# First version of a hand-synchronised DLRM tower: mixed one-hot and gathered embedding lookup, packed pairwise dots, DRAM re-layout and a three-layer MLP, pipelined over blocks of 256 samples

A Trainium2 kernel in raw Bass, reviewed for correctness before it was run.

## The reference

~~~python
import numpy as np
import jax
import jax.numpy as jnp
def _softmax(x, axis=-1):
    return jax.nn.softmax(x, axis=axis)
def _gelu(x):
    return jax.nn.gelu(x, approximate=True)
def _silu(x):
    return jax.nn.silu(x)
def _sigmoid(x):
    return jax.nn.sigmoid(x)
def _layernorm(x, axis=-1, eps=1e-05):
    m = jnp.mean(x, axis=axis, keepdims=True)
    v = jnp.var(x, axis=axis, keepdims=True)
    return (x - m) / jnp.sqrt(v + eps)
def _scatter_add(tgt, idx, src, axis=0):
    return tgt.at[idx].add(src)
def _segment_sum(src, seg, n):
    return jax.ops.segment_sum(src, seg, n)
kernel_name = 'mk_dlrm_tower_d1_rec_r8_2e50d0'
def setup_inputs(seed: int=0):
    np.random.seed(seed)
    _w = jnp.asarray
    def _rec_inputs():
        import jax
        import jax.numpy as jnp
        _tk = jax.random.key(seed)
        dense_ctx = jax.random.normal(jax.random.fold_in(_tk, 190), (2048, 16), jnp.float32)
        ids = jnp.stack([jax.random.randint(jax.random.fold_in(_tk, 200 + f), (2048,), 0, v, jnp.int32) for f, v in enumerate([1250, 12500, 1000, 1000, 1250, 1250, 1000, 1000, 1000, 125000, 12500, 12500, 1000, 12500, 1250, 12500, 1000, 1250, 1250, 1000, 12500, 1250, 1000, 12500, 1000, 12500, 1000])], axis=1)
        tbl_0 = 0.05 * jax.random.normal(jax.random.fold_in(_tk, 500 + 0), (1250, 128), jnp.float32)
        tbl_1 = 0.05 * jax.random.normal(jax.random.fold_in(_tk, 500 + 1), (12500, 128), jnp.float32)
        tbl_2 = 0.05 * jax.random.normal(jax.random.fold_in(_tk, 500 + 2), (1000, 128), jnp.float32)
        tbl_3 = 0.05 * jax.random.normal(jax.random.fold_in(_tk, 500 + 3), (1000, 128), jnp.float32)
        tbl_4 = 0.05 * jax.random.normal(jax.random.fold_in(_tk, 500 + 4), (1250, 128), jnp.float32)
        tbl_5 = 0.05 * jax.random.normal(jax.random.fold_in(_tk, 500 + 5), (1250, 128), jnp.float32)
        tbl_6 = 0.05 * jax.random.normal(jax.random.fold_in(_tk, 500 + 6), (1000, 128), jnp.float32)
        tbl_7 = 0.05 * jax.random.normal(jax.random.fold_in(_tk, 500 + 7), (1000, 128), jnp.float32)
        tbl_8 = 0.05 * jax.random.normal(jax.random.fold_in(_tk, 500 + 8), (1000, 128), jnp.float32)
        tbl_9 = 0.05 * jax.random.normal(jax.random.fold_in(_tk, 500 + 9), (125000, 128), jnp.float32)
        tbl_10 = 0.05 * jax.random.normal(jax.random.fold_in(_tk, 500 + 10), (12500, 128), jnp.float32)
        tbl_11 = 0.05 * jax.random.normal(jax.random.fold_in(_tk, 500 + 11), (12500, 128), jnp.float32)
        tbl_12 = 0.05 * jax.random.normal(jax.random.fold_in(_tk, 500 + 12), (1000, 128), jnp.float32)
        tbl_13 = 0.05 * jax.random.normal(jax.random.fold_in(_tk, 500 + 13), (12500, 128), jnp.float32)
        tbl_14 = 0.05 * jax.random.normal(jax.random.fold_in(_tk, 500 + 14), (1250, 128), jnp.float32)
        tbl_15 = 0.05 * jax.random.normal(jax.random.fold_in(_tk, 500 + 15), (12500, 128), jnp.float32)
        tbl_16 = 0.05 * jax.random.normal(jax.random.fold_in(_tk, 500 + 16), (1000, 128), jnp.float32)
        tbl_17 = 0.05 * jax.random.normal(jax.random.fold_in(_tk, 500 + 17), (1250, 128), jnp.float32)
        tbl_18 = 0.05 * jax.random.normal(jax.random.fold_in(_tk, 500 + 18), (1250, 128), jnp.float32)
        tbl_19 = 0.05 * jax.random.normal(jax.random.fold_in(_tk, 500 + 19), (1000, 128), jnp.float32)
        tbl_20 = 0.05 * jax.random.normal(jax.random.fold_in(_tk, 500 + 20), (12500, 128), jnp.float32)
        tbl_21 = 0.05 * jax.random.normal(jax.random.fold_in(_tk, 500 + 21), (1250, 128), jnp.float32)
        tbl_22 = 0.05 * jax.random.normal(jax.random.fold_in(_tk, 500 + 22), (1000, 128), jnp.float32)
        tbl_23 = 0.05 * jax.random.normal(jax.random.fold_in(_tk, 500 + 23), (12500, 128), jnp.float32)
        tbl_24 = 0.05 * jax.random.normal(jax.random.fold_in(_tk, 500 + 24), (1000, 128), jnp.float32)
        tbl_25 = 0.05 * jax.random.normal(jax.random.fold_in(_tk, 500 + 25), (12500, 128), jnp.float32)
        tbl_26 = 0.05 * jax.random.normal(jax.random.fold_in(_tk, 500 + 26), (1000, 128), jnp.float32)
        _rk = jax.random.fold_in(_tk, 7)
        W_top1 = 0.0521996 * jax.random.normal(jax.random.fold_in(_tk, 801), (367, 512), jnp.float32)
        W_top2 = 0.0441942 * jax.random.normal(jax.random.fold_in(_tk, 802), (512, 256), jnp.float32)
        W_top3 = 0.0625 * jax.random.normal(jax.random.fold_in(_tk, 803), (256, 1), jnp.float32)
        b_top1 = jnp.zeros((512,), jnp.float32)
        b_top2 = jnp.zeros((256,), jnp.float32)
        return (dense_ctx, ids, tbl_0, tbl_1, tbl_2, tbl_3, tbl_4, tbl_5, tbl_6, tbl_7, tbl_8, tbl_9, tbl_10, tbl_11, tbl_12, tbl_13, tbl_14, tbl_15, tbl_16, tbl_17, tbl_18, tbl_19, tbl_20, tbl_21, tbl_22, tbl_23, tbl_24, tbl_25, tbl_26, W_top1, b_top1, W_top2, b_top2, W_top3)
    dense_ctx, ids, tbl_0, tbl_1, tbl_2, tbl_3, tbl_4, tbl_5, tbl_6, tbl_7, tbl_8, tbl_9, tbl_10, tbl_11, tbl_12, tbl_13, tbl_14, tbl_15, tbl_16, tbl_17, tbl_18, tbl_19, tbl_20, tbl_21, tbl_22, tbl_23, tbl_24, tbl_25, tbl_26, W_top1, b_top1, W_top2, b_top2, W_top3 = _rec_inputs()
    def _L0_rec_setup():
        import jax, jax.numpy as jnp
        import numpy as np
        def _tri_indices(num_feas):
            return np.array([i * num_feas + j for j in range(1, num_feas) for i in range(j)], dtype=np.int32)
        key = jax.random.key(seed)
        batch, num_feas, embed_dim = (2048, 27, 128)
        inputs = jax.random.normal(key, (batch, num_feas, embed_dim), dtype=jnp.float32)
        return {'inputs': inputs, 'num_feas': num_feas}
    _L0_rec_all = _L0_rec_setup()
    _L0_rec_in = {k: v for k, v in _L0_rec_all.items() if k in ()}
    del _L0_rec_all
    return {'dense_ctx': dense_ctx, 'ids': ids, 'tbl_0': tbl_0, 'tbl_1': tbl_1, 'tbl_2': tbl_2, 'tbl_3': tbl_3, 'tbl_4': tbl_4, 'tbl_5': tbl_5, 'tbl_6': tbl_6, 'tbl_7': tbl_7, 'tbl_8': tbl_8, 'tbl_9': tbl_9, 'tbl_10': tbl_10, 'tbl_11': tbl_11, 'tbl_12': tbl_12, 'tbl_13': tbl_13, 'tbl_14': tbl_14, 'tbl_15': tbl_15, 'tbl_16': tbl_16, 'tbl_17': tbl_17, 'tbl_18': tbl_18, 'tbl_19': tbl_19, 'tbl_20': tbl_20, 'tbl_21': tbl_21, 'tbl_22': tbl_22, 'tbl_23': tbl_23, 'tbl_24': tbl_24, 'tbl_25': tbl_25, 'tbl_26': tbl_26, 'W_top1': W_top1, 'b_top1': b_top1, 'W_top2': W_top2, 'b_top2': b_top2, 'W_top3': W_top3}
def reference(dense_ctx, ids, tbl_0, tbl_1, tbl_2, tbl_3, tbl_4, tbl_5, tbl_6, tbl_7, tbl_8, tbl_9, tbl_10, tbl_11, tbl_12, tbl_13, tbl_14, tbl_15, tbl_16, tbl_17, tbl_18, tbl_19, tbl_20, tbl_21, tbl_22, tbl_23, tbl_24, tbl_25, tbl_26, W_top1, b_top1, W_top2, b_top2, W_top3):
    import jax
    import jax.numpy as jnp
    def _L0_rec_ref(inputs, num_feas):
        import jax, jax.numpy as jnp
        import numpy as np
        def _tri_indices(num_feas):
            return np.array([i * num_feas + j for j in range(1, num_feas) for i in range(j)], dtype=np.int32)
        dot = jnp.einsum('bnd,bmd->bnm', inputs, inputs)
        idx = jnp.asarray(_tri_indices(num_feas))
        flat = dot.reshape(inputs.shape[0], num_feas * num_feas)
        return flat[:, idx]
    e = jnp.stack([tbl_0[ids[:, 0]], tbl_1[ids[:, 1]], tbl_2[ids[:, 2]], tbl_3[ids[:, 3]], tbl_4[ids[:, 4]], tbl_5[ids[:, 5]], tbl_6[ids[:, 6]], tbl_7[ids[:, 7]], tbl_8[ids[:, 8]], tbl_9[ids[:, 9]], tbl_10[ids[:, 10]], tbl_11[ids[:, 11]], tbl_12[ids[:, 12]], tbl_13[ids[:, 13]], tbl_14[ids[:, 14]], tbl_15[ids[:, 15]], tbl_16[ids[:, 16]], tbl_17[ids[:, 17]], tbl_18[ids[:, 18]], tbl_19[ids[:, 19]], tbl_20[ids[:, 20]], tbl_21[ids[:, 21]], tbl_22[ids[:, 22]], tbl_23[ids[:, 23]], tbl_24[ids[:, 24]], tbl_25[ids[:, 25]], tbl_26[ids[:, 26]]], axis=1)
    z = _L0_rec_ref(e, 27)
    z = z.reshape(z.shape[0], -1)
    h = jnp.concatenate([z, dense_ctx], axis=1)
    h = jnp.maximum(h @ W_top1 + b_top1, 0.0)
    h = jnp.maximum(h @ W_top2 + b_top2, 0.0)
    y = h @ W_top3
    return y
_drawn_inputs = setup_inputs
def setup_inputs(seed=0):
    import zlib
    import numpy as np
    out = dict(_drawn_inputs(seed))
    spreads = {'b_top1': (0.0, 0.1), 'b_top2': (0.0, 0.1)}
    factors = {}
    for name, (base, spread) in spreads.items():
        noise = np.random.default_rng([zlib.crc32(name.encode()), seed]).standard_normal(out[name].shape)
        drawn = base * np.exp(spread * noise) if base else spread * noise
        out[name] = jnp.asarray(drawn.astype(out[name].dtype))
    for name, factor in factors.items():
        out[name] = (out[name] * factor).astype(out[name].dtype)
    return out
~~~

## The kernel

A first version; none has passed the check yet.

The kernel looks up 27 embeddings per sample, forms all pairwise dot products, appends the dense context and runs the top MLP, with explicit semaphores on every engine. Eight 1000-row tables stay in SBUF as a float32r high part plus a low part and are read by one-hot matmuls; the other 19 are gathered by indirect DMA and transposed on TensorE. Four samples share one 128-column matmul, and the diagonal 27x27 squares go through a DRAM scratch whose stride-28 view yields the 351 pairs as rows for layer 1. Blocks alternate between two buffers, so the MLP of block b-1 and the one-hot lookup of block b+1 overlap the dots of block b.

~~~python
import concourse.bass as bass
from concourse import mybir
from contextlib import ExitStack
P = 128
BATCH, D = 2048, 128
FEATURES = 27
DENSE = 16
SIZES = [1250, 12500, 1000, 1000, 1250, 1250, 1000, 1000, 1000, 125000, 12500, 12500, 1000, 12500, 1250,
         12500, 1000, 1250, 1250, 1000, 12500, 1250, 1000, 12500, 1000, 12500, 1000]
ONEHOT = [2, 3, 6, 7, 8, 12, 16, 19]
GATHERED = [f for f in range(FEATURES) if f not in ONEHOT]
SLOTS = GATHERED + ONEHOT
NG, NO = len(GATHERED), len(ONEHOT)
BLK = 256
BLOCKS = BATCH // BLK
TILES = BLK // P
QUAD = 4
NQ = BLK // QUAD
PAD = P // QUAD
VOCAB = 1000
CHUNKS = 8
VP = VOCAB // CHUNKS
HALF = CHUNKS // 2
GROUPS = [range(a, min(a + 4, NG)) for a in range(0, NG, 4)]
NGR = len(GROUPS)
PAIRS_OH = NO // 2
LEAD_UNITS = PAIRS_OH
BLOCK_UNITS = TILES * NGR + PAIRS_OH
QUADS_BANK = 4
UNIT_BANKS = 2
UNIT_Q = QUADS_BANK * UNIT_BANKS
UNITS = NQ // UNIT_Q
UNITS_TILE = UNITS // TILES
SQ = FEATURES * FEATURES
H1, H2 = 512, 256
M1, M2 = H1 // P, H2 // P
MLP_STEPS = M1 + M2 + 1
STRIDE = FEATURES + 1
KMAX = 13
I_CHUNKS = [(0, 9), (9, 18), (18, 26)]
DENSE_HALF = DENSE // 2
DENSE_AT = 9 * KMAX
FAR_AT = 8 * KMAX
K_ROWS = [DENSE_AT + DENSE_HALF, DENSE_AT + DENSE_HALF, FAR_AT + 13]
def onehot_unit(v):
    return NGR + v if v < 2 else 2 * NGR + v
def tile_unit(q, last):
    return q * (NGR + (0 if last else 2))
def build(nc, ids_gather, ids_onehot, dense, tables, w1, b1, w2, b2, w3, y):
    f32, f32r, i32 = mybir.dt.float32, mybir.dt.float32r, mybir.dt.int32
    ALU = mybir.AluOpType
    ACT = mybir.ActivationFunctionType
    dots_dram = nc.dram_tensor("dots_dram", (BLOCKS, SQ, QUAD, NQ), f32).ap()
    with ExitStack() as ctx:
        def sb(name, shape, dt):
            return ctx.enter_context(nc.sbuf_tensor(name, shape, dt))
        def pb(name, shape):
            return ctx.enter_context(nc.psum_tensor(name, shape, f32))
        def sem(name):
            return ctx.enter_context(nc.semaphore(name))
        tab_hi = sb("tab_hi", [P, NO, CHUNKS, D], f32r)
        tab_lo = sb("tab_lo", [P, NO, CHUNKS, D], f32r)
        emb = sb("emb", [P, 2, BLK, PAD], f32)
        rows = sb("rows", [P, TILES, NG, D], f32)
        idx = sb("idx", [P, 2 * TILES, NG], i32)
        idb = sb("idb", [P, 4, BLK], i32)
        mask = sb("mask", [P, 2, HALF, BLK], f32r)
        dots = sb("dots", [P, 2, FEATURES, NQ], f32)
        zT = sb("zT", [P, 2, 3, BLK], f32)
        w1_sb = sb("w1_sb", [P, 3, H1], f32)
        w2_sb = sb("w2_sb", [P, M1, H2], f32)
        w3_sb = sb("w3_sb", [P, M2], f32)
        b1_sb = sb("b1_sb", [P, M1], f32)
        b2_sb = sb("b2_sb", [P, M2], f32)
        h1 = sb("h1", [P, M1, BLK], f32)
        h2 = sb("h2", [P, M2, BLK], f32)
        y_sb = sb("y_sb", [1, 2, BLK], f32)
        ident = sb("ident", [P, P], f32)
        cmp_i = sb("cmp_i", [P, CHUNKS], i32)
        cmp = sb("cmp", [P, CHUNKS], f32)
        staged = emb[0:VP, 1, :, :].rearrange("p a s -> p (a s)").rearrange(
            "p (f n) -> p f n", f=NO)
        emb_ps = pb("emb_ps", [P, 2, 512])
        dots_ps = pb("dots_ps", [P, 2, UNIT_BANKS, 512])
        mlp_ps = pb("mlp_ps", [P, 2, 512])
        table_in = [sem(f"table_in{f}") for f in range(NO)]
        idx_in = [sem(f"idx_in{k}") for k in range(2 * TILES)]
        idb_in = [sem(f"idb_in{k}") for k in range(4)]
        weights_in = sem("weights_in")
        gathered = [[sem(f"gathered{q}_{g}") for g in range(NGR)] for q in range(TILES)]
        ident_zeroed = sem("ident_zeroed")
        ident_ready = sem("ident_ready")
        cmp_iota = sem("cmp_iota")
        cmp_ready = sem("cmp_ready")
        hi_ready = sem("hi_ready")
        lo_ready = sem("lo_ready")
        pads_zero = sem("pads_zero")
        mask_ready = sem("mask_ready")
        mask_used = sem("mask_used")
        tile_full = sem("tile_full")
        emb_ps_empty = sem("emb_ps_empty")
        dots_ps_full = sem("dots_ps_full")
        dots_ps_empty = sem("dots_ps_empty")
        mlp_ps_full = sem("mlp_ps_full")
        mlp_ps_empty = sem("mlp_ps_empty")
        dots_out = [sem(f"dots_out{k}") for k in range(2)]
        z_in = [sem(f"z_in{k}") for k in range(2)]
        y_out = [sem(f"y_out{k}") for k in range(2)]
        block = ctx.enter_context(nc.Block())
        def unit0(b):
            return LEAD_UNITS + BLOCK_UNITS * b
        def run_blocks(engine, step):
            step(0, 0, 0)
            with engine.Fori(0, BLOCKS // 2 - 1) as pair:
                step(2 * pair + 1, 1, pair)
                step(2 * pair + 2, 0, pair + 1)
            step(BLOCKS - 1, 1, BLOCKS // 2 - 1)
        def is_int(x, v):
            return isinstance(x, int) and x == v
        @block.sync
        def _(sp):
            def load_idx(b, parity, nth):
                for q in range(TILES):
                    k = parity * TILES + q
                    sp.dma_start(idx[:, k, :], ids_gather[:, bass.ds((b * TILES + q) * NG, NG)]
                                 ).then_inc(idx_in[k], 16)
            def load_idb(b, f):
                sp.dma_start(idb[:, f % 4, :],
                             ids_onehot[f:f + 1, bass.ds(b * BLK, BLK)].broadcast_to([P, BLK])
                             ).then_inc(idb_in[f % 4], 16)
            def store_y(b, parity):
                sp.wait_ge(mlp_ps_empty, MLP_STEPS * b + MLP_STEPS)
                sp.dma_start(y[0:1, bass.ds(b * BLK, BLK)], y_sb[0:1, parity, :]).then_inc(y_out[parity], 16)
            load_idx(0, 0, 0)
            for f in range(4):
                load_idb(0, f)
            for f in range(NO):
                for a, z in ((0, 112), (112, VP)):
                    sp.dma_start(staged[a:z, f, :],
                                 tables[ONEHOT[f]].rearrange("(p c) d -> p (c d)", c=CHUNKS)[a:z, :]
                                 ).then_inc(table_in[f], 16)
            row = 0
            for c in range(3):
                sp.dma_start(w1_sb[0:K_ROWS[c], c, :], w1[row:row + K_ROWS[c], :]).then_inc(weights_in, 16)
                row += K_ROWS[c]
            sp.dma_start(w2_sb[:, :, :], w2.rearrange("(m p) n -> p m n", p=P)).then_inc(weights_in, 16)
            sp.dma_start(w3_sb[:, :], w3).then_inc(weights_in, 16)
            sp.dma_start(b1_sb[:, :], b1).then_inc(weights_in, 16)
            sp.dma_start(b2_sb[:, :], b2).then_inc(weights_in, 16)
            for f in range(4, NO):
                sp.wait_ge(mask_ready, 2 * (f - 4) + 2)
                load_idb(0, f)
            def step(b, parity, nth):
                last = is_int(b, BLOCKS - 1)
                if not last:
                    if not is_int(b, 0):
                        sp.wait_ge(tile_full, TILES * NGR * b)
                    load_idx(b + 1, 1 - parity, nth)
                    for f in range(NO):
                        sp.wait_ge(mask_ready, 2 * (NO * (b + 1) + f - 4) + 2)
                        load_idb(b + 1, f)
                if not is_int(b, 0):
                    store_y(b - 1, 1 - parity)
                sp.wait_ge(dots_ps_empty, UNITS * b + UNITS)
                square = dots_dram[bass.ds(b, 1), :, :, :].rearrange(
                    "o (i j) s g -> (o i) j s g", j=FEATURES)
                for s in range(QUAD):
                    sp.dma_start(square[:, :, s, :], dots[PAD * s:PAD * s + FEATURES, parity, :, :]
                                 ).then_inc(dots_out[parity], 16)
                if not is_int(b, 0):
                    sp.wait_ge(mlp_ps_full, MLP_STEPS * (b - 1))
                sp.wait_ge(dots_out[parity], 16 * QUAD * (nth + 1))
                flat = dots_dram[bass.ds(b, 1), 0:STRIDE * 26, :, :].rearrange(
                    "o (i c) s g -> (o i) c (s g)", c=STRIDE)
                for c, (a, z) in enumerate(I_CHUNKS):
                    sp.dma_start(zT[0:(z - a) * KMAX, parity, c, :], flat[a:z, 1:KMAX + 1, :]
                                 ).then_inc(z_in[parity], 16)
                sp.dma_start(zT[FAR_AT:FAR_AT + 13, parity, 2, :], flat[0:13, KMAX + 1, :]
                             ).then_inc(z_in[parity], 16)
                for c in range(2):
                    sp.dma_start(zT[DENSE_AT:DENSE_AT + DENSE_HALF, parity, c, :],
                                 dense[c * DENSE_HALF:(c + 1) * DENSE_HALF, bass.ds(b * BLK, BLK)]
                                 ).then_inc(z_in[parity], 16)
            run_blocks(sp, step)
            store_y(BLOCKS - 1, 1)
            for k in range(2):
                sp.wait_ge(y_out[k], 16 * (BLOCKS // 2))
        @block.gpsimd
        def _(pool):
            nc.gpsimd.iota(cmp_i[:, :], pattern=[[1, CHUNKS]], base=0, channel_multiplier=CHUNKS
                           ).then_inc(cmp_iota, 1)
            nc.gpsimd.memset(ident[:, :], 0.0).then_inc(ident_zeroed, 1)
            pool.wait_ge(ident_zeroed, 1)
            nc.gpsimd.affine_select(out=ident[:, :], in_=ident[:, :], compare_op=ALU.not_equal, fill=1.0,
                                    base=0, pattern=[[-1, P]], channel_multiplier=1).then_inc(ident_ready, 1)
            groups_read = pool.alloc_register("groups_read")
            idx_count = [pool.alloc_register(f"idx_count{k}") for k in range(2)]
            for reg in [groups_read] + idx_count:
                pool.reg_mov(reg, 0)
            def step(b, parity, nth):
                pool.reg_add(idx_count[parity], idx_count[parity], 16)
                for q in range(TILES):
                    k = parity * TILES + q
                    for g, group in enumerate(GROUPS):
                        if not is_int(b, 0):
                            pool.reg_add(groups_read, groups_read, 1)
                        pool.wait_ge(ident_ready, 1)
                        if g == 0:
                            pool.wait_ge(idx_in[k], idx_count[parity])
                        if not is_int(b, 0):
                            pool.wait_ge(tile_full, groups_read)
                        for r in group:
                            nc.gpsimd.indirect_dma_start(
                                rows[:, q, r, :], None, tables[GATHERED[r]][:, :],
                                bass.IndirectOffsetOnAxis(idx[:, k, r:r + 1], 0)).then_inc(gathered[q][g], 16)
            run_blocks(pool, step)
        @block.scalar
        def _(act):
            for f in range(NO):
                act.wait_ge(table_in[f], 32)
                nc.scalar.copy(tab_hi[0:VP, f, :, :], staged[:, f, :].rearrange("p (c d) -> p c d", c=CHUNKS)
                               ).then_inc(hi_ready, 1)
            def empty_onehot(b, offset, v, parity):
                act.wait_ge(mask_used, 2 * (NO * b + 2 * v + 2))
                nc.scalar.copy(emb[:, parity, :, NG + 2 * v:NG + 2 * v + 2],
                               emb_ps[:, offset % 2, :].rearrange("p (k b) -> p b k", k=2)
                               ).then_inc(emb_ps_empty, 1)
            def empty_tile(b, parity, q, last):
                for g, group in enumerate(GROUPS):
                    offset = tile_unit(q, last) + g
                    act.wait_ge(tile_full, TILES * NGR * b + NGR * q + g + 1)
                    k = len(group)
                    nc.scalar.copy(emb[:, parity, q * P:(q + 1) * P, group[0]:group[0] + k],
                                   emb_ps[:, offset % 2, 0:k * P].rearrange("p (k b) -> p b k", k=k)
                                   ).then_inc(emb_ps_empty, 1)
            def relu(b, m):
                act.wait_ge(mlp_ps_full, MLP_STEPS * b + m // 2 * 2 + 2)
                if m < M1:
                    out, bias, at = h1[:, m, :], b1_sb[:, m:m + 1], m
                else:
                    out, bias, at = h2[:, m - M1, :], b2_sb[:, m - M1:m - M1 + 1], m - M1
                nc.scalar.activation(out, mlp_ps[:, at // 2, at % 2 * BLK:(at % 2 + 1) * BLK], ACT.Relu,
                                     bias=bias).then_inc(mlp_ps_empty, 1)
            def empty_y(b, parity):
                act.wait_ge(mlp_ps_full, MLP_STEPS * b + MLP_STEPS)
                nc.scalar.copy(y_sb[0:1, parity, :].rearrange("p (g s) -> p g s", s=QUAD),
                               mlp_ps[0:1, 1, 0:BLK].rearrange("p (s g) -> p g s", s=QUAD)
                               ).then_inc(mlp_ps_empty, 1)
            for v in range(PAIRS_OH):
                empty_onehot(0, v, v, 0)
            act.wait_ge(weights_in, 16 * 7)
            act.wait_ge(pads_zero, 1)
            def step(b, parity, nth):
                first, last = is_int(b, 0), is_int(b, BLOCKS - 1)
                empty_tile(b, parity, 0, last)
                if not last:
                    empty_onehot(b + 1, onehot_unit(0), 0, 1 - parity)
                if not first:
                    for m in range(M1 + M2):
                        relu(b - 1, m)
                if not last:
                    empty_onehot(b + 1, onehot_unit(1), 1, 1 - parity)
                if not first:
                    if parity == 1:
                        act.wait_ge(y_out[0], 16 * nth)
                    else:
                        act.wait_ge(y_out[1], 16 * (nth - 1))
                    empty_y(b - 1, 1 - parity)
                empty_tile(b, parity, 1, last)
                if not last:
                    for v in (2, 3):
                        empty_onehot(b + 1, onehot_unit(v), v, 1 - parity)
            run_blocks(act, step)
            for m in range(M1 + M2):
                relu(BLOCKS - 1, m)
            act.wait_ge(y_out[1], 16 * (BLOCKS // 2 - 1))
            empty_y(BLOCKS - 1, 1)
        @block.vector
        def _(dve):
            nc.vector.memset(emb[:, 0, :, FEATURES:PAD], 0.0)
            dve.wait_ge(cmp_iota, 1)
            nc.vector.tensor_copy(cmp[:, :], cmp_i[:, :]).then_inc(cmp_ready, 1)
            dve.wait_ge(cmp_ready, 1)
            def masks(b, f, ids_before):
                dve.wait_ge(idb_in[f % 4], 16 * (ids_before + 1))
                for h in range(2):
                    n = 2 * (NO * b + f) + h
                    if not (isinstance(n, int) and n < 2):
                        dve.wait_ge(mask_used, n - 1)
                    for c in range(HALF):
                        at = h * HALF + c
                        made = nc.vector.tensor_scalar(mask[0:VP, h, c, :], idb[0:VP, f % 4, :],
                                                       cmp[0:VP, at:at + 1], None, ALU.is_equal)
                    made.then_inc(mask_ready, 1)
            for f in range(NO):
                dve.wait_ge(hi_ready, f + 1)
                nc.vector.tensor_tensor(
                    tab_lo[0:VP, f, :, :].rearrange("p c d -> p (c d)"), staged[:, f, :],
                    tab_hi[0:VP, f, :, :].rearrange("p c d -> p (c d)").bitcast(f32),
                    ALU.subtract).then_inc(lo_ready, 1)
                masks(0, f, f // 4)
            dve.wait_ge(lo_ready, NO)
            nc.vector.memset(emb[:, 1, :, FEATURES:PAD], 0.0).then_inc(pads_zero, 1)
            def step(b, parity, nth):
                last = is_int(b, BLOCKS - 1)
                if not is_int(b, 0):
                    dve.wait_ge(dots_out[parity], 16 * QUAD * nth)
                for u in range(UNITS):
                    if not last:
                        masks(b + 1, u, (b + 1) * (NO // 4) + u // 4)
                    dve.wait_ge(dots_ps_full, UNITS * b + u + 1)
                    for s in range(QUAD):
                        a, z = PAD * s, PAD * s + FEATURES
                        src = dots_ps[a:z, u % 2, :, 0:QUADS_BANK * QUAD * FEATURES].rearrange(
                            "p a (c t j) -> p a c t j", c=QUADS_BANK, t=QUAD)[:, :, :, s, :]
                        dst = dots[a:z, parity, :, u * UNIT_Q:(u + 1) * UNIT_Q].rearrange(
                            "p j (a c) -> p a c j", a=UNIT_BANKS)
                        taken = nc.vector.tensor_copy(dst, src)
                    taken.then_inc(dots_ps_empty, 1)
            run_blocks(dve, step)
        @block.tensor
        def _(pe):
            def onehot(b, f, n, offset):
                if f % 2 == 0 and not (isinstance(n, int) and n < 2):
                    pe.wait_ge(emb_ps_empty, n - 1)
                out = emb_ps[:, offset % 2, f % 2 * BLK:(f % 2 + 1) * BLK]
                for h in range(2):
                    pe.wait_ge(mask_ready, 2 * (NO * b + f) + h + 1)
                    for c in range(HALF):
                        at = h * HALF + c
                        nc.tensor.matmul(out, tab_hi[0:VP, f, at, :], mask[0:VP, h, c, :],
                                         start=(at == 0), stop=False)
                        done = nc.tensor.matmul(out, tab_lo[0:VP, f, at, :], mask[0:VP, h, c, :],
                                                start=False, stop=(at == CHUNKS - 1))
                    done.then_inc(mask_used, 1)
            def tile(b, q, nth, last):
                for g, group in enumerate(GROUPS):
                    offset = tile_unit(q, last) + g
                    pe.wait_ge(emb_ps_empty, unit0(b) + offset - 1)
                    pe.wait_ge(gathered[q][g], 16 * len(group) * (b + 1))
                    for i, r in enumerate(group):
                        done = nc.tensor.transpose(emb_ps[:, offset % 2, i * P:(i + 1) * P], rows[:, q, r, :],
                                                   ident[:, :])
                    done.then_inc(tile_full, 1)
            def dot_unit(b, parity, u):
                n = UNITS * b + u
                if not (isinstance(n, int) and n < 2):
                    pe.wait_ge(dots_ps_empty, n - 1)
                for i in range(UNIT_Q):
                    at = (u * UNIT_Q + i) * QUAD
                    col = i % QUADS_BANK * QUAD * FEATURES
                    done = nc.tensor.matmul(
                        dots_ps[:, u % 2, i // QUADS_BANK, col:col + QUAD * FEATURES].rearrange(
                            "p (t j) -> p t j", t=QUAD),
                        emb[:, parity, at:at + QUAD, :], emb[:, parity, at:at + QUAD, 0:FEATURES],
                        start=True, stop=True)
                done.then_inc(dots_ps_full, 1)
            def layer1(b, parity, nth):
                pe.wait_ge(z_in[parity], 16 * 6 * (nth + 1))
                pe.wait_ge(mlp_ps_empty, MLP_STEPS * b)
                for m in range(M1):
                    for c in range(3):
                        done = nc.tensor.matmul(mlp_ps[:, m // 2, m % 2 * BLK:(m % 2 + 1) * BLK],
                                                w1_sb[0:K_ROWS[c], c, m * P:(m + 1) * P],
                                                zT[0:K_ROWS[c], parity, c, :], start=(c == 0), stop=(c == 2))
                    done.then_inc(mlp_ps_full, 1)
            def layer2(b):
                pe.wait_ge(mlp_ps_empty, MLP_STEPS * b + M1)
                for m in range(M2):
                    for c in range(M1):
                        done = nc.tensor.matmul(mlp_ps[:, 0, m * BLK:(m + 1) * BLK],
                                                w2_sb[:, c, m * P:(m + 1) * P], h1[:, c, :],
                                                start=(c == 0), stop=(c == M1 - 1))
                    done.then_inc(mlp_ps_full, 1)
            def layer3(b):
                pe.wait_ge(mlp_ps_empty, MLP_STEPS * b + M1 + M2)
                for c in range(M2):
                    done = nc.tensor.matmul(mlp_ps[0:1, 1, 0:BLK], w3_sb[:, c:c + 1], h2[:, c, :],
                                            start=(c == 0), stop=(c == M2 - 1))
                done.then_inc(mlp_ps_full, 1)
            for f in range(NO):
                pe.wait_ge(lo_ready, f + 1)
                onehot(0, f, f // 2, f // 2)
            pe.wait_ge(ident_ready, 1)
            pe.wait_ge(weights_in, 16 * 7)
            pe.wait_ge(pads_zero, 1)
            def step(b, parity, nth):
                first, last = is_int(b, 0), is_int(b, BLOCKS - 1)
                for q in range(TILES):
                    tile(b, q, nth, last)
                    pe.wait_ge(emb_ps_empty, unit0(b) + tile_unit(q, last) + NGR)
                    for i in range(UNITS_TILE):
                        u = q * UNITS_TILE + i
                        dot_unit(b, parity, u)
                        if not last:
                            v = u // 2
                            onehot(b + 1, u, unit0(b) + onehot_unit(v), onehot_unit(v))
                        if not first and q == 0:
                            if i == 1:
                                layer1(b - 1, 1 - parity, nth - (1 if parity == 0 else 0))
                            if i == 2:
                                layer2(b - 1)
                            if i == 3:
                                layer3(b - 1)
            run_blocks(pe, step)
            layer1(BLOCKS - 1, 1, BLOCKS // 2 - 1)
            layer2(BLOCKS - 1)
            layer3(BLOCKS - 1)
def pair_column(a, c):
    i, j = min(a, c), max(a, c)
    return j * (j - 1) // 2 + i
def layer1_rows():
    pairs = FEATURES * (FEATURES - 1) // 2
    def pair(row):
        return pair_column(SLOTS[row // FEATURES], SLOTS[row % FEATURES])
    order = []
    for c, (a, z) in enumerate(I_CHUNKS):
        order += [pair(STRIDE * i + k) for i in range(a, z) for k in range(1, KMAX + 1)]
        if c < 2:
            order += [pairs + c * DENSE_HALF + i for i in range(DENSE_HALF)]
    order += [pair(STRIDE * i + KMAX + 1) for i in range(13)]
    return order
def kernel(**inputs):
    import numpy as _np
    import concourse.bacc as _bacc
    from concourse import mybir as _mybir
    from concourse.bass_utils import run_bass_kernel_spmd as _run
    nc = _bacc.Bacc("TRN2", target_bir_lowering=False, num_devices=1)
    ids = _np.asarray(inputs["ids"])
    arrays = {
        "ids_gather": ids.reshape(BATCH // P, P, FEATURES)[:, :, GATHERED].transpose(1, 0, 2).reshape(P, -1),
        "ids_onehot": ids[:, ONEHOT].T,
        "dense": _np.asarray(inputs["dense_ctx"]).reshape(BLOCKS, NQ, QUAD, DENSE).transpose(
            3, 0, 2, 1).reshape(DENSE, BATCH),
        "w1": _np.asarray(inputs["W_top1"])[layer1_rows(), :],
        "b1": _np.asarray(inputs["b_top1"]).reshape(M1, P).T,
        "w2": _np.asarray(inputs["W_top2"]),
        "b2": _np.asarray(inputs["b_top2"]).reshape(M2, P).T,
        "w3": _np.asarray(inputs["W_top3"]).reshape(M2, P).T,
    }
    for f in range(FEATURES):
        arrays[f"tbl_{f}"] = _np.asarray(inputs[f"tbl_{f}"])
    arrays = {k: _np.ascontiguousarray(v) for k, v in arrays.items()}
    aps = {k: nc.dram_tensor(k, v.shape, _mybir.dt.from_np(v.dtype), kind="ExternalInput").ap()
           for k, v in arrays.items()}
    y = nc.dram_tensor("y", (1, BATCH), _mybir.dt.float32, kind="ExternalOutput").ap()
    build(nc, aps["ids_gather"], aps["ids_onehot"], aps["dense"], [aps[f"tbl_{f}"] for f in range(FEATURES)],
          aps["w1"], aps["b1"], aps["w2"], aps["b2"], aps["w3"], y)
    r = _run(nc, [arrays], core_ids=[0])
    return r.results[0]["y"].reshape(BATCH, 1)
~~~

## The check

The check is the build for the chip, then a run in the instruction-level simulator with its race detector on. The run must end, and the outputs must be finite and agree with the reference within bounds. The ways it can end:

A. it passes
B. a data race: two accesses to the same memory (SBUF, PSUM or DRAM) that nothing orders, a PSUM bank conflict among them
C. a semaphore race: a wait that different increments can meet, or an increment or clear that is not ordered with a wait and can change what the wait sees
D. deadlock or hang: instructions wait on each other for ever, whether the build finds the cycle, the simulator stops, or the run times out
E. NaN or inf turns up in an output or on the way
F. wrong values: finite, but they differ from the reference by more than the check allows
G. a read of memory that was never written or still holds another tile's data, or an access out of bounds
H. the build refuses the kernel: no space, an operand or instruction that the hardware rules do not allow, or a check of the builder such as low-precision accumulation
I. the chip stops the program with an error

## The review, before the run

**Space.** The SBUF tensors sum to about 202,100 bytes per partition, below the roughly 208 KiB the Trainium skill's SBUF page calls usable. `emb_ps`, `dots_ps` and `mlp_ps` take 2+4+2 banks, exactly eight. About 48 semaphores are used.

**`emb_ps` ring.** Units run 0–3 in the lead, then 14 per block: tile 0 at 0–4, one-hot pairs at 5 and 6, tile 1 at 7–11, pairs at 12 and 13. In the last block tile 1 sits at 5–9. `unit0(b) = 4 + 14b` is even, so `offset % 2` equals the global parity. TensorE waits `emb_ps_empty >= n-1`, meaning unit n-2 is drained. ScalarE empties in the same order. A one-hot pair never straddles a `tile()` call. The odd feature's `start` clears only bits, and the even feature's group has already stopped.

**Masks and ids.** Half n waits `mask_used >= n-1`, the use of half n-2. Id load F waits `mask_ready >= 2(F-4)+2`. `idb_in[f % 4]` receives two loads per block, which matches `(b + 1) * (NO // 4) + u // 4`.

**Gathers.** `groups_read` reaches 10(b-1)+5q+g+1, exactly the transposes that free that row group. `gathered[q][g]` is waited at its full total. The next gathers on it follow `tile_full`, so no partial count can satisfy the wait. An `idx` slot is reloaded after `tile_full >= 10b`.

**`staged` alias on `emb[:, 1]`.** ScalarE reads are covered by `hi_ready`, VectorE reads by `dve.wait_ge(lo_ready, NO)`. The pad memset then releases `pads_zero`. ScalarE and TensorE both wait for it before touching parity 1.

**Dots.** Unit n waits `dots_ps_empty >= n-1`, and the two units occupy disjoint bank pairs. VectorE reads partitions 32s to 32s+26 and takes column block `s`, the true diagonal. A `dots` buffer is rewritten after `dots_out[parity] >= 64*nth`.

**MLP banks.** `relu` waits for both halves of a bank (`m // 2 * 2 + 2`). ScalarE therefore reads bank 0 while TensorE writes bank 1. Layer 2 waits for four empties, layer 3 for six and the next layer 1 for 7b. `zT` is refilled after `mlp_ps_full >= 7(b-1)`, so block b-2 is finished. The six `z_in` DMAs match `16 * 6 * (nth + 1)`.

**Outputs.** ScalarE's `y_out` thresholds count the earlier stores of that parity. The final waits are 64 each, for four stores per parity.

**Deadlock.** In step b, SP loads ids 0–3 for b+1 at once. Ids 4–7 need masks 0–3 of b+1, which VectorE and TensorE can produce without further help from SP. `store_y(b-1)` needs layer 3 of b-1, whose `zT` was issued in the previous SP step. ScalarE's order (pair 0, `relu`, pair 1, `empty_y`) agrees with TensorE's. No cycle was found in the lead, the three loop trips or the tail.

**Indices.** Row 28i+k is pair (i, i+k), or (i+1, i+k-27) after wrapping. k=1..13 over i=0..25 gives differences 1–13 and 15–26. The extra row k=14, i=0..12 gives difference 14. That is 338+13 = 351 pairs, each once. The K rows 125+125+117 = 367 match `layer1_rows()`. Dense columns and the `y_sb` reordering both use sample = 4g+s.

**Numerics and initialisation.** The one-hot matmuls read only the 125 written partitions. Pads are zeroed. High plus low float32r keeps the lookup close to fp32, and every float32r operand is written by an instruction with that output dtype.

**Least trusted.** The doubt is in what the builder accepts. `flat` merges a size-1 dim with a non-matching stride (729 against 28*26). The copy into `zT[0:(z - a) * KMAX, parity, c, :]` pairs a [117, 256] destination with a [9, 13, 256] source. Element counts agree and the layout is correct. Many loop-dependent wait expressions also need registers, and Pool waits on hand-kept registers.

A 0.60, B 0.07, C 0.03, D 0.05, E 0.01, F 0.05, G 0.03, H 0.15, I 0.01

Forecast: A

## The result

The version passed the check.

## Why

The pass shows that every access the race detector saw was ordered, that the run ended, and that the outputs agreed with the reference. No earlier version and no run with a wait removed is shown. The orderings below are read from the code, and every slip named is not run.

**`emb_ps` ring.** TensorE and ScalarE number the units alike: four in the lead, then 14 per block, and ten in the last block. TensorE waits `emb_ps_empty >= n - 1`, so unit n-2 has left the bank, and ScalarE reads the other bank meanwhile. The last block has no one-hot units, and `return q * (NGR + (0 if last else 2))` accounts for that. There `unit0(7)` is 102, and tile 0 brings the count to 107. Tile 1's first wait is 102 + 5 - 1 = 106, which is met. With the middle-block offset of 7 it would be 108. TensorE would wait for an empty that ScalarE cannot give before tile 1 is transposed, so the kernel would hang.

**`emb` itself.** ScalarE writes it and TensorE reads it. Before the dots TensorE waits `unit0(b) + tile_unit(q, last) + NGR`, which covers this tile and, as lower numbers, all one-hot units of the block. For reuse, `act.wait_ge(mask_used, 2 * (NO * b + 2 * v + 2))` also serves as a release. TensorE raises that count for block b+1 only after it has issued the dots of block b-1, the last readers of that buffer. `tile_full` does the same for the gathered slots.

**`rows` and the shared gather semaphores.** Up to four DMAs count on one semaphore. The wait is for the full total, `16 * len(group) * (b + 1)`. `pool.wait_ge(tile_full, groups_read)` holds the next round until the transposes of the previous one are done. Without it, new rows could overwrite data still being read, and increments of two rounds could mix.

**MLP banks.** `m // 2 * 2 + 2` makes `relu` wait for both halves of a bank. With `m + 1`, ScalarE could read columns 0–255 of bank 0 while TensorE wrote columns 256–511 of it. The PSUM page of the Trainium skill says that disjoint columns of one bank and quadrant still collide.

**DRAM round trip.** The store and the reload are both issued by SP, but issue order does not order the data. `sp.wait_ge(dots_out[parity], 16 * QUAD * (nth + 1))` stands between them for all four stores. `dots_dram` has a separate slice per block, so it is never reused.

**`staged` alias.** The parity-1 pad memset comes after `dve.wait_ge(lo_ready, NO)`. Placed beside the parity-0 memset, it would have been unordered against the table loads into the same bytes.

**Values.** Rows 28i+k, with k = 1..13 and i = 0..25, give 338 pairs. The extra k = 14 rows give 13 more, so each of the 351 pairs appears once. `layer1_rows()` builds the weights in the same order. Sample 4g+s is kept through `dots`, `dense` and the copy into `y_sb`. The columns of a matmul that mix different samples are never copied out, because VectorE takes block `s` on partitions 32s to 32s+26.

**Not settled.** The pass does not give the size of the remaining error, or say how much of the agreement depends on the low float32r part. It does not show which waits are redundant. Some appear to be: ScalarE's first write into `emb[:, 1]` already follows VectorE's memset through the mask counts.

## On a chip

No chip run is shown, so the float32r split, the collision-free PSUM use and the speed are unconfirmed there. A collision on silicon can give wrong data and an error status. That none occurs rests on the waits in the code and on the simulator's detector.

## The review in hindsight

The forecast was right. What decided it was numbering the `emb_ps` units with the shorter last block included, "In the last block tile 1 sits at 5–9", and then walking the engines through lead, loop and tail for a cycle. The index arithmetic, which reached 351 pairs each once and 367 weight rows, covered the index side of the wrong-values case.

There are real gaps. The review treats `emb` only as an alias for `staged`, and never says what protects it from block to block. ScalarE fills one parity for block b+1 while TensorE reads the other. That is safe because `mask_used` and `tile_full` are raised by TensorE after its older dots, and because the dots wait for the ring count. The DRAM round trip got similar treatment: the review names the reuse of `dots`, but not the wait that orders the store to `dots_dram` before the reload.

The place it trusted least, the `flat` view and the [117, 256] against [9, 13, 256] copy, turned out to be accepted. Giving the builder 0.15 was fair, since nothing in the code alone could settle it.

## What to carry to other kernels

In a hand-synchronised pipeline, number every use of a PSUM ring across lead, loop and last trip, and check that producer and consumer derive the same number where the last trip is shorter. For each double buffer, find the wait that releases it; it may be a count kept for another purpose, which then depends on the engine's program order. When a DMA reads what an earlier DMA wrote, look for a wait on the full completion count, because the Trainium skill's DMA page says a shared queue does not order them.
